# Destination group starts in their own buffer, with the window checks and the path flag spread over later trips of the source loop

A Trainium2 kernel in raw Bass, reviewed for correctness before it was run.

## The reference

~~~python
import numpy as np
import jax
import jax.numpy as jnp
def _softmax(x, axis=-1):
    return jax.nn.softmax(x, axis=axis)
def _gelu(x):
    return jax.nn.gelu(x, approximate=True)
def _silu(x):
    return jax.nn.silu(x)
def _sigmoid(x):
    return jax.nn.sigmoid(x)
def _layernorm(x, axis=-1, eps=1e-05):
    m = jnp.mean(x, axis=axis, keepdims=True)
    v = jnp.var(x, axis=axis, keepdims=True)
    return (x - m) / jnp.sqrt(v + eps)
def _scatter_add(tgt, idx, src, axis=0):
    return tgt.at[idx].add(src)
def _segment_sum(src, seg, n):
    return jax.ops.segment_sum(src, seg, n)
kernel_name = 'mk_gnn_preln_d2_gnn_r64_59b6d0'
def setup_inputs(seed: int=0):
    np.random.seed(seed)
    _w = jnp.asarray
    def _rec_inputs():
        import jax
        import jax.numpy as jnp
        _gk = jax.random.key(seed)
        x = -0.000202 + 1 * jax.random.normal(jax.random.fold_in(_gk, 1), (100000, 64), jnp.float32)
        src = jax.random.randint(jax.random.fold_in(_gk, 2), (50000,), 0, 100000, jnp.int32)
        dst = jax.random.randint(jax.random.fold_in(_gk, 3), (50000,), 0, 100000, jnp.int32)
        _o = jnp.argsort(dst, stable=True)
        src = src[_o]
        dst = dst[_o]
        edge_attr_32 = -5.16925e-05 + 1.00005 * jax.random.normal(jax.random.fold_in(_gk, 13), (50000, 32), jnp.float32)
        return (x, src, dst, edge_attr_32)
    x, src, dst, edge_attr_32 = _rec_inputs()
    def _L0_gnn_setup():
        import jax, jax.numpy as jnp
        import numpy as np
        N_NODES = 100000
        N_EDGES = 50000
        EDGE_OUT = 32
        HID = 128
        NODE_OUT = 64
        N_GRAPHS = 16
        key = jax.random.key(seed)
        ks = jax.random.split(key, 9)
        x = jax.random.normal(ks[0], (N_NODES, 64), dtype=jnp.float32)
        edge_index = jax.random.randint(ks[1], (2, N_EDGES), 0, N_NODES, dtype=jnp.int64)
        edge_attr = jax.random.normal(ks[2], (N_EDGES, EDGE_OUT), dtype=jnp.float32)
        u = jax.random.normal(ks[3], (N_GRAPHS, 1), dtype=jnp.float32)
        batch = jnp.sort(jax.random.randint(ks[4], (N_NODES,), 0, N_GRAPHS, dtype=jnp.int64))
        d_in = 3 * EDGE_OUT + 1
        W1 = jax.random.normal(ks[5], (d_in, HID), dtype=jnp.float32) / np.sqrt(d_in)
        b1 = jnp.zeros((HID,), dtype=jnp.float32)
        W2 = jax.random.normal(ks[6], (HID, NODE_OUT), dtype=jnp.float32) / np.sqrt(HID)
        b2 = jnp.zeros((NODE_OUT,), dtype=jnp.float32)
        return {'x': x, 'edge_index': edge_index, 'edge_attr': edge_attr, 'u': u, 'batch': batch, 'W1': W1, 'b1': b1, 'W2': W2, 'b2': b2}
    _L0_gnn_all = _L0_gnn_setup()
    _L0_gnn_in = {k: v for k, v in _L0_gnn_all.items() if k in ('u', 'W1', 'b1', 'W2', 'b2')}
    del _L0_gnn_all
    def _L1_gnn_setup():
        import jax, jax.numpy as jnp
        import numpy as np
        N_NODES = 100000
        key = jax.random.key(seed)
        k1, k2, k3, k4, k5 = jax.random.split(key, 5)
        feat = jax.random.normal(k1, (N_NODES, 64), dtype=jnp.float32)
        W = jax.random.normal(k2, (64, 64), dtype=jnp.float32) * 0.125
        b = jax.random.normal(k3, (64,), dtype=jnp.float32) * 0.01
        E = 25000
        src = jax.random.randint(k4, (E,), 0, N_NODES, dtype=jnp.int32)
        dst = jax.random.randint(k5, (E,), 0, N_NODES, dtype=jnp.int32)
        return {'feat': feat, 'W': W, 'b': b, 'src': src, 'dst': dst}
    _L1_gnn_all = _L1_gnn_setup()
    _L1_gnn_in = {k: v for k, v in _L1_gnn_all.items() if k in ('W', 'b')}
    del _L1_gnn_all
    return {'x': x, 'src': src, 'dst': dst, 'edge_attr_32': edge_attr_32, 'L0_gnn_u': _L0_gnn_in['u'], 'L0_gnn_W1': _L0_gnn_in['W1'], 'L0_gnn_b1': _L0_gnn_in['b1'], 'L0_gnn_W2': _L0_gnn_in['W2'], 'L0_gnn_b2': _L0_gnn_in['b2'], 'L1_gnn_W': _L1_gnn_in['W'], 'L1_gnn_b': _L1_gnn_in['b']}
def reference(x, src, dst, edge_attr_32, L0_gnn_u, L0_gnn_W1, L0_gnn_b1, L0_gnn_W2, L0_gnn_b2, L1_gnn_W, L1_gnn_b):
    import jax
    import jax.numpy as jnp
    def _L0_gnn_ref(x, edge_index, edge_attr, u, batch, W1, b1, W2, b2):
        import jax, jax.numpy as jnp
        import numpy as np
        N_NODES = 100000
        N_EDGES = 50000
        EDGE_OUT = 32
        HID = 128
        NODE_OUT = 64
        N_GRAPHS = 16
        N = x.shape[0]
        row = edge_index[0]
        seg_sum = jax.ops.segment_sum(edge_attr, row, num_segments=N)
        seg_max = jax.ops.segment_max(edge_attr, row, num_segments=N)
        cnt = jax.ops.segment_sum(jnp.ones((edge_attr.shape[0], 1), edge_attr.dtype), row, num_segments=N)
        seg_mean = seg_sum / jnp.maximum(cnt, 1.0)
        seg_max = jnp.where(cnt > 0, seg_max, 0.0)
        h = jnp.concatenate([seg_sum, seg_max, seg_mean, u[batch]], axis=1)
        h = jax.nn.relu(h @ W1 + b1)
        return h @ W2 + b2
    def _L1_gnn_ref(feat, W, b, src, dst):
        import jax, jax.numpy as jnp
        import numpy as np
        N_NODES = 100000
        agg = jax.ops.segment_sum(feat[src], dst, num_segments=feat.shape[0])
        h = agg @ W.T + b
        return jax.nn.relu(h)
    edge_index = jnp.stack([src, dst])
    batch0 = jnp.zeros((100000,), jnp.int32)
    h = jnp.maximum(_layernorm(x, axis=-1), 0.0)
    x = x + _L0_gnn_ref(h, edge_index, edge_attr_32, L0_gnn_u, batch0, L0_gnn_W1, L0_gnn_b1, L0_gnn_W2, L0_gnn_b2)
    h = jnp.maximum(_layernorm(x, axis=-1), 0.0)
    x = x + _L1_gnn_ref(h, L1_gnn_W, L1_gnn_b, src, dst)
    return x
_drawn_inputs = setup_inputs
def setup_inputs(seed=0):
    import zlib
    import numpy as np
    out = dict(_drawn_inputs(seed))
    spreads = {'L0_gnn_b1': (0.0, 0.1), 'L0_gnn_b2': (0.0, 0.1)}
    factors = {'L1_gnn_b': 8.0}
    for name, (base, spread) in spreads.items():
        noise = np.random.default_rng([zlib.crc32(name.encode()), seed]).standard_normal(out[name].shape)
        drawn = base * np.exp(spread * noise) if base else spread * noise
        out[name] = jnp.asarray(drawn.astype(out[name].dtype))
    for name, factor in factors.items():
        out[name] = (out[name] * factor).astype(out[name].dtype)
    return out
~~~

## The kernel before

This version passed the check below.

Parts that the change does not touch are left out, as marked.

~~~python
from contextlib import ExitStack
import concourse.bass as bass
from concourse import mybir
F32 = mybir.dt.float32
I32 = mybir.dt.int32
U32 = mybir.dt.uint32
U8 = mybir.dt.uint8
BF16 = mybir.dt.bfloat16
F16 = mybir.dt.float16
ALU = mybir.AluOpType
ACT = mybir.ActivationFunctionType
AX = mybir.AxisListType
P = 128
N = 100000
E = 50000
FE = 32
D = 64
HID = 128
EPS = 1e-5
COLS = 512
POS = P * COLS
BT = 4
BLK = BT * P
BLOCKS = -(-E // BLK)
PAIRS = BLOCKS // 2
STEP = 1024
UNIT = 128
PER = 8
WP = 112
CONST = (126, 127)
AHEAD = 1
REC = 66
KEY = 64
ROW = 4 * REC
GROUPS = 800
SPAN = 12
LAST = BLOCKS * PER
PAD = GROUPS * UNIT
DUMMY = STEP
ROWS = BLOCKS * STEP + DUMMY
HALF_E = E // 2
LOW = 15
SPLIT = 507 * P
LOW_TOP = SPLIT + 255
HIGH_ADD = 2 ** 16 + 256 - SPLIT
BIG = 3.4028e38
XRING = 8
HRING = 2
LEAD = 4
SP_LOADS = (6, 4)
RRING = 4
WRING = 4
ORING = 3
TAIL = 12
SRC_REC, SRC_WIN, SRC_HOT, SRC_EXP, SRC_ADD, SRC_PUT = 1, 3, 5, 6, 7, 9
DST_TAKE, DST_CONV, DST_REC, DST_WIN, DST_HOT, DST_EXP, DST_ADD, DST_PUT = 1, 2, 3, 6, 8, 9, 10, 12
assert BLOCKS % 2 == 0 and N <= BLOCKS * STEP and PAD % STEP == 0
assert HALF_E < 2 ** LOW and LOW_TOP < 255 * 256 and PAD + HIGH_ADD < 2 ** 17
assert BT * REC <= DUMMY // P * D
assert HRING * STEP <= SPAN * GROUPS // 2
def valid(n):
    return 0 <= n < BLOCKS
def build(nc, x, src, dst, edge_attr, u, W1, b1, W2, b2, W, b, out):
    T = nc.dram_tensor("node_table", [ROWS, D], F32).ap()
    rows_src = nc.dram_tensor("rows_src", [3, POS], F32).ap()
    rows_dst = nc.dram_tensor("rows_dst", [1, POS], F32).ap()
    recs = [nc.dram_tensor(f"records{s}", [(BLOCKS + 1) * BLK, REC], F32).ap() for s in range(2)]
    with ExitStack() as ctx:
        def sb(name, shape, dt=F32):
            return ctx.enter_context(nc.sbuf_tensor(name, shape, dt))
        def ps(name, shape):
            return ctx.enter_context(nc.psum_tensor(name, shape, F32))
        def sem(name):
            return ctx.enter_context(nc.semaphore(name))
# ... lines 75 to 93 left out
        node_of = sb("node_of", [P, STEP])
        base_i = sb("base_i", [P, GROUPS], I32)
        group_of = sb("group_of", [P, GROUPS], F16)
        span_f = sb("span_f", [P, SPAN])
        limit_i = sb("limit_i", [1, GROUPS], I32)
        limit = sb("limit", [1, GROUPS])
        pad_rec = sb("pad_rec", [P, DUMMY // P * D])
        w1_s = sb("w1_s", [96, HID])
# ... lines 102 to 131 left out
        ends = sb("ends", [P, COLS])
        side_out = sb("side_out", [P, 2])
        side_in = sb("side_in", [P, 2])
        row_f = sb("row_f", [1, P])
        rowmax = sb("rowmax", [P, 1])
        pmax = sb("pmax", [1, P + 1])
        carry_p = sb("carry_p", [P, 1])
        dn_f = sb("dn_f", [P, COLS])
        ds_f = sb("ds_f", [P, COLS])
        pair = sb("pair", [P, 2], I32)
        gi = [sb(f"gi{s}", [P, COLS], I32) for s in range(2)]
        share = sb("share", [P, COLS])
        sx = sb("sx", [P, COLS], I32)
        rn = [sb(f"rn{s}", [P, COLS]) for s in range(2)]
        low_node_i = sb("low_node_i", [P, 2], I32)
        low_node = sb("low_node", [P, 1])
        bound = sb("bound", [P, SPAN])
        bound_u = sb("bound_u", [P, SPAN])
        signs = sb("signs", [P, SPAN])
        less = sb("less", [P, SPAN + 1])
        in_group = sb("in_group", [P, SPAN], F16)
        shared = sb("shared", [P, SPAN * GROUPS], F16)
        above = shared[:, :].rearrange("p (k g) -> p k g", g=GROUPS)
        shared_f = shared[:, :].bitcast(F32)
        sign_out = sb("sign_out", [P, COLS])
        over = sb("over", [1, GROUPS])
        over2 = sb("over2", [1, GROUPS])
        start_row = [sb(f"start_row{s}", [1, GROUPS], I32) for s in range(2)]
        start_f = sb("start_f", [1, GROUPS])
        wrong = sb("wrong", [P, 6])
        wrong1 = sb("wrong1", [P, 1])
        fast = sb("fast", [1, 1], I32)
        xa = [sb(f"xa{b_}", [P, BT, D]) for b_ in range(XRING)]
        source_i = sb("source_i", [P, BT], I32)
        stage_i = sb("stage_i", [P, BT], I32)
        c_rows = [sb(f"c_rows{b_}", [96, 2 * BLK]) for b_ in range(2)]
        feats = [sb(f"feats{b_}", [96, BLK]) for b_ in range(2)]
        carry = sb("carry", [96, 1])
        hid = [sb(f"hid{b_}", [P, BLK]) for b_ in range(2)]
        dn_i, ds_i = hid[0][:, :].bitcast(I32), hid[1][:, :].bitcast(I32)
        rec = [sb(f"rec{b_}", [P, BT, REC]) for b_ in range(RRING)]
        win = [sb(f"win{b_}", [P, 8, REC]) for b_ in range(WRING)]
        hot0 = [sb(f"oneh{b_}", [P, PER, UNIT]) for b_ in range(HRING)]
        hot1 = [shared_f[:, STEP * b_:STEP * (b_ + 1)].rearrange("p (s n) -> p s n", n=UNIT) for b_ in range(HRING)]
        hots = (hot0, hot1)
        din = [sb(f"din{b_}", [P, 2, BLK]) for b_ in range(2)]
        dout = [sb(f"dout{b_}", [P, 2, BLK]) for b_ in range(ORING)]
        stat = [sb(f"stat{b_}", [P, BT, 6]) for b_ in range(2)]
        mv = [sb(f"mv{b_}", [P, BT, 2]) for b_ in range(2)]
        sd = [sb(f"sd{b_}", [P, BT]) for b_ in range(2)]
        rstd = [sb(f"rstd{b_}", [P, BT]) for b_ in range(2)]
        nmr = [sb(f"nmr{b_}", [P, BT]) for b_ in range(2)]
        hn = [sb(f"hn{b_}", [P, BT, D]) for b_ in range(2)]
        agg = [sb(f"agg{b_}", [P, 2 * P]) for b_ in range(2)]
        whole = sb("whole", [P, BT, D])
        gagg = sb("gagg", [D + 1, BLK])
        p_g = [ps(f"p_g{b_}", [P, BLK]) for b_ in range(2)]
        p_z = [ps(f"p_z{b_}", [P, BLK]) for b_ in range(2)]
        p_m = [ps(f"p_m{b_}", [P, BLK]) for b_ in range(2)]
# ... lines 191 to 297 left out
        def window_rows(side, at):
            return rec_bytes[side][bass.ds(at, WP * ROW)].rearrange("(p b) -> p b", b=ROW)
        left = N - (BLOCKS - 1) * STEP - 512
        def rec_rows(side, n):
            return recs[side][BLK * n:BLK * (n + 1), :].rearrange("(p t) r -> p (t r)", t=BT)
        @block.sync
        def _(sp):
# ... lines 305 to 341 left out
            def windows(side, m):
                g = BLOCKS * side + m
                starts = start_row[side][0:1, PER * m:PER * m + SP_LOADS[side]]
                _, at = nc.values_load_multi_w_load_instructions(starts, engines=[mybir.EngineType.SP], min_val=0, max_val=E * ROW,
                                                                 skip_runtime_bounds_check_because="each start is a count of rows, lowered to its limit on the chip")
                for n in range(AHEAD + 1) if m == 0 else [min(m + AHEAD, BLOCKS - 1)]:
                    stored = BLOCKS * side + n
                    sp.wait_ge(rec_out[stored % RRING], 16 * (stored // RRING + 1))
# ... lines 350 to 444 left out
        def _(pool):
# ... lines 446 to 459 left out
            pool.wait_ge(s_dpad, 1)
            g.iota(base_i[:, :], [[1, GROUPS]], base=0, channel_multiplier=0).then_inc(s_numbers, 1)
            pool.wait_ge(s_numbers, 1)
            g.iota(limit_i[:, :], [[BLK, GROUPS // PER], [0, PER]], base=(AHEAD + 1) * BLK - 2 * WP, channel_multiplier=0).then_inc(s_numbers, 1)
            pool.wait_ge(s_numbers, 2)
            g.iota(node_of_i[:, :], [[1, STEP]], base=0, channel_multiplier=0).then_inc(s_numbers, 1)
# ... lines 466 to 470 left out
            link(g.memset(one_b[:, :], 1.0))
            link(g.memset(wrong[:, :], 0.0))
            link(g.memset(pad_rec[:, :], -1.0))
            link(g.memset(gagg[D:D + 1, :], 1.0))
# ... lines 475 to 478 left out
            link(g.memset(less[:, 0:1], 0.0))
            g.affine_select(out=ident[:, :], in_=ident[:, :], compare_op=ALU.not_equal, fill=1.0, base=0,
                                 pattern=[[-1, P]], channel_multiplier=1).then_inc(s_const, 1)
            pool.wait_ge(s_const, 1)
            link(g.memset(shifted[:, :], 0.0))
            link(g.affine_select(out=shifted[:, :], in_=shifted[:, :], compare_op=ALU.not_equal, fill=1.0, base=1,
                                 pattern=[[-1, P + 2]], channel_multiplier=1))
            pool.wait_ge(s_bound, 1)
            pool.wait_ge(s_signs, SPAN)
            link(g.tensor_scalar(less[:, 1:SPAN + 1], signs[:, :], 0.5, COLS / 2, ALU.mult, ALU.add))
            link(g.tensor_tensor(in_group[:, :], less[:, 1:SPAN + 1], less[:, 0:SPAN], ALU.subtract))
            pool.wait_ge(s_steps, 2 * SPAN)
            pool.sem_inc(s_above, 1)
# ... lines 492 to 563 left out
        def _(act):
# ... lines 565 to 569 left out
                    last.then_inc(s_signs, 1)
                    signs_n[0] += 1
                    if k < SPAN - 1:
                        act.wait_ge(s_signs, signs_n[0])
            signs_n = [0]
            act.wait_ge(s_numbers, 3)
            s.copy(group_of[:, :], base_i[:, :]).then_inc(s_cast, 1)
            act.wait_ge(s_dpad, 1)
            act.wait_ge(s_dstl, 96)
            s.copy(dn_f[:, :], dn_i[:, :]).then_inc(s_dcast, 1)
            s.copy(ds_f[:, :], ds_i[:, :]).then_inc(s_dplane, 1)
            act.wait_ge(s_dcast, 1)
            act.wait_ge(s_bound, 1)
            count_below(dn_f)
            act.wait_ge(s_cast, 1)
            for k in range(SPAN):
                s.activation(above[:, k, :], group_of[:, :], ACT.Sign, bias=bound_u[:, k:k + 1], scale=-1.0).then_inc(s_steps, 1)
            act.wait_ge(s_steps, SPAN)
            for k in range(SPAN):
                s.activation(above[:, k, :], above[:, k, :], ACT.Relu, scale=-1.0).then_inc(s_steps, 1)
            s.activation(limit[:, :], limit_i[:, :], ACT.Copy, scale=float(ROW))
            s.copy(node_of[:, :], node_of_i[:, :]).then_inc(s_cast, 1)
            act.wait_ge(s_cast, 2)
            act.wait_ge(s_dturn, 1)
            for to, of in ((gi[1], p_z[0]), (rn[1], p_z[1])):
                last = s.copy(to[:, :].rearrange("c (n t) -> c t n", t=BT), of[:, :].rearrange("c (t n) -> c t n", n=P))
            last.then_inc(s_dcols, 1)
            act.wait_ge(s_base, 1)
            for h, row in enumerate(p_s[1]):
                last = s.copy(start_f[:, 400 * h:400 * (h + 1)], row[0:1, 0:400])
            last.then_inc(s_near, 1)
            act.wait_ge(s_wts, 1)
            for t in hot0:
                last = s.copy(t[96:P, :, :], ident[96:P, CONST[0]:CONST[0] + 1].unsqueeze(2).to_broadcast([P - 96, PER, UNIT]))
            last.then_inc(s_hot0, 1)
            act.wait_ge(s_hot0, 1)
            for r, t in enumerate(win):
                s.copy(t[96:P, :, 0:D], added_rows[96:P, :].unsqueeze(1).to_broadcast([P - 96, PER, D])).then_inc(s_preset, 1)
                act.wait_ge(s_preset, r + 1)
            def upper_windows(side, m):
                g = BLOCKS * side + m
                starts = start_row[side][0:1, PER * m + SP_LOADS[side]:PER * (m + 1)]
                _, at = nc.values_load_multi_w_load_instructions(starts, engines=[mybir.EngineType.Activation], min_val=0, max_val=E * ROW,
                                                                 skip_runtime_bounds_check_because="each start is a count of rows, lowered to its limit on the chip")
                for n in range(AHEAD + 1) if m == 0 else [min(m + AHEAD, BLOCKS - 1)]:
                    stored = BLOCKS * side + n
                    act.wait_ge(rec_out[stored % RRING], 16 * (stored // RRING + 1))
                if side == 1 and m < WRING or m >= BLOCKS - DST_WIN:
                    act.wait_ge(expanded, g - WRING + 1)
                for q in range(PER - SP_LOADS[side]):
                    s.dma_start(win[g % WRING][0:WP, SP_LOADS[side] + q, :].bitcast(U8), window_rows(side, at[q])).then_inc(win_in[g % WRING], 16)
            def load_rows(k):
                act.wait_ge(feats_ok, 2 * k - 2)
                for r in range(3):
                    s.dma_start(c_rows[k % 2][FE * r:FE * (r + 1), :], rows_src[r, 2 * BLK * k:2 * BLK * (k + 1)].partition_broadcast(FE)).then_inc(rows_in[k % 2], 16)
            def hidden(n):
                act.wait_ge(z_ok, n + 1)
                s.activation(hid[n % 2][:, :].rearrange("p (t n) -> p n t", n=P), p_z[n % 2][:, :].rearrange("p (n t) -> p n t", t=BT),
                             ACT.Relu, bias=bias_z[:, :]).then_inc(hid_ok, 1)
            def record(side, n):
                k = BLOCKS * side + n
                act.wait_ge(m_ok, k + 1)
                s.copy(rec[k % RRING][:, :, KEY], rn[side][:, BT * n:BT * (n + 1)])
                s.copy(rec[k % RRING][:, :, 0:D], delta(k)).then_inc(copied, 1)
            def store_rec(side, n):
                k = BLOCKS * side + n
                act.wait_ge(copied, k + 1)
                s.dma_start(rec_rows(side, n), rec[k % RRING][:, :, :].rearrange("p t r -> p (t r)")).then_inc(rec_out[k % RRING], 16)
            def from_columns(to, of):
                return s.copy(to[:, :].rearrange("c (n t) -> c t n", t=BT), of[:, :].rearrange("c (t n) -> c t n", n=P))
            act.wait_ge(s_pt[0], 15)
            from_columns(gi[0], p_t).then_inc(s_gi, 1)
# ... lines 642 to 649 left out
            for n in range(BLOCKS + SRC_WIN):
# ... lines 651 to 654 left out
                if n == 3:
                    act.wait_ge(s_base, 2)
                    for h, row in enumerate(p_s[0]):
                        last = s.copy(start_f[:, 400 * h:400 * (h + 1)], row[0:1, 0:400])
                    last.then_inc(s_near, 1)
                if valid(n - SRC_REC):
# ... lines 661 to 695 left out
        def _(dve):
# ... lines 697 to 725 left out
            def positions():
                v.tensor_copy(pos_f[:, :], pos_i[:, :])
                link(v.tensor_scalar(srcs_i[:, :], pos_i[:, :], DUMMY - 1, None, ALU.bitwise_and))
                link(v.tensor_scalar(dummy_f[:, :], srcs_i[:, :], float(BLOCKS * STEP), None, ALU.add))
                link(v.tensor_scalar(next_pos[:, :], pos_f[:, :], 1.0, None, ALU.add))
            def three_parts(row, at):
                link(v.tensor_copy(part_b[0][:, :], row[:, :]))
                link(v.tensor_tensor(part_f[0][:, :], row[:, :], part_b[0][:, :], ALU.subtract))
                link(v.tensor_copy(part_b[1][:, :], part_f[0][:, :]))
                link(v.tensor_tensor(part_f[1][:, :], part_f[0][:, :], part_b[1][:, :], ALU.subtract))
                link(v.tensor_scalar(part_f[1][:, :], part_f[1][:, :], ident[:, at + 2:at + 3], None, ALU.mult))
                link(v.scalar_tensor_tensor(part_f[2][:, :], part_b[1][:, :], ident[:, at + 1:at + 2], part_f[1][:, :], ALU.mult, ALU.add))
                link(v.scalar_tensor_tensor(part_f[1][:, :], part_b[0][:, :], ident[:, at + 0:at + 1], part_f[2][:, :], ALU.mult, ALU.add))
            def constant_c():
                three_parts(c_neg, 0)
                link(v.tensor_copy(nc3[:, :, :], part_f[1][:, :].unsqueeze(1).to_broadcast([P, BT, D])))
            def constant_rows():
                link(v.tensor_scalar(part_f[1][:, :], c_bc[:, :], ident[:, CONST[0]:CONST[0] + 1], None, ALU.mult))
                link(v.scalar_tensor_tensor(added_rows[:, :], b_bc[:, :], ident[:, CONST[1]:CONST[1] + 1], part_f[1][:, :], ALU.mult, ALU.add))
                v.tensor_copy(rowmax[:, :], eps_t[:, :]).then_inc(s_wts, 1)
            def bounds(first_node_i):
                link(v.tensor_scalar(low_node_i[:, 0:1], first_node_i, 7, None, ALU.logical_shift_right))
                link(v.tensor_copy(low_node[:, :], low_node_i[:, 0:1]))
                link(v.tensor_scalar(bound_u[:, :], span_f[:, :], low_node[:, 0:1], None, ALU.add))
                v.tensor_scalar(bound[:, :], bound_u[:, :], float(UNIT), UNIT / 2 - 0.5, ALU.mult, ALU.add).then_inc(s_bound, 1)
            def rows_above():
                for k in range(SPAN):
                    v.tensor_scalar(above[:, k, :], group_of[:, :], bound_u[:, k:k + 1], None, ALU.is_gt)
                dve.wait_ge(s_signs, SPAN * 2)
                link(v.tensor_scalar(less[:, 1:SPAN + 1], signs[:, :], 0.5, COLS / 2, ALU.mult, ALU.add))
                v.tensor_tensor(in_group[:, :], less[:, 1:SPAN + 1], less[:, 0:SPAN], ALU.subtract).then_inc(s_above, 1)
            def dst_group_starts():
                dve.wait_ge(s_near, 1)
                dve.wait_ge(s_cast, 2)
                v.scalar_tensor_tensor(start_row[1][:, :], start_f[:, :], float(ROW), limit[:, :], ALU.mult, ALU.min)
                v.scalar_tensor_tensor(over2[:, :], start_f[:, :], float(ROW), limit[:, :], ALU.mult, ALU.is_gt)
                link(v.tensor_tensor(over[:, 0:LAST], start_f[:, 1:LAST + 1], start_f[:, 0:LAST], ALU.subtract))
                link(v.scalar_tensor_tensor(over[:, 0:LAST], over[:, 0:LAST], float(WP), over2[:, 0:LAST], ALU.is_gt, ALU.add))
                link(v.reduce_sum(wrong[0:1, 1:2], over[:, 0:LAST], AX.X))
                link(v.tensor_scalar(wrong[0:1, 5:6], start_f[:, LAST:LAST + 1], float(E), None, ALU.not_equal))
            def group_starts():
                last = LAST
                dve.wait_ge(s_near, 2)
                v.scalar_tensor_tensor(start_row[0][:, :], start_f[:, :], float(ROW), limit[:, :], ALU.mult, ALU.min).then_inc(s_start, 1)
                link(v.scalar_tensor_tensor(over2[:, :], start_f[:, :], float(ROW), limit[:, :], ALU.mult, ALU.is_gt))
                link(v.tensor_tensor(over[:, 0:last], start_f[:, 1:last + 1], start_f[:, 0:last], ALU.subtract))
                link(v.scalar_tensor_tensor(over[:, 0:last], over[:, 0:last], float(WP), over2[:, 0:last], ALU.is_gt, ALU.add))
                v.reduce_sum(wrong[0:1, 0:1], over[:, 0:last], AX.X)
                link(v.tensor_scalar(wrong[0:1, 4:5], start_f[:, last:last + 1], float(E), None, ALU.not_equal))
            def beside_turn(t):
                if t == 0:
                    dve.wait_ge(s_const, 1)
                    dve.wait_ge(s_dstl, 96)
                    bounds(dn_i[:, 0:1])
                elif t == 1:
                    dve.wait_ge(s_dcast, 1)
                    link(v.tensor_tensor(ends[:, 1:COLS], dn_f[:, 1:COLS], dn_f[:, 0:COLS - 1], ALU.is_lt))
                elif t == 3:
                    link(v.reduce_sum(wrong[:, 2:3], ends[:, 1:COLS], AX.X))
                elif t == 6:
                    full = E // COLS
                    v.tensor_tensor(wrong[0:full, 3:4], pair[0:full, 1:2], pair[0:full, 0:1], ALU.is_lt)
                elif t == 4:
                    halves_first()
                elif t == 5:
                    row_of_empty()
                elif t == 7:
                    weights_turned()
                elif t == 8:
                    constant_c()
                elif t == 9:
                    constant_rows()
                elif t == 11:
                    positions()
# ... lines 800 to 804 left out
            def encode():
                v.tensor_scalar(td[:, :], node_i[:, :], 2.0, float(HIGH_ADD - LOW_TOP), ALU.mult, ALU.add)
                link(v.tensor_scalar(ka[:, :], node_i[:, :], -1.0, float(LOW_TOP), ALU.mult, ALU.add))
                link(v.scalar_tensor_tensor(tm[:, :], node_i[:, :], float(SPLIT), td[:, :], ALU.is_ge, ALU.mult))
                link(v.tensor_tensor(kb[:, :].bitcast(I32), ka[:, :], tm[:, :], ALU.add))
                link(v.scalar_tensor_tensor(ka[:, :].bitcast(I32), kb[:, :].bitcast(I32), LOW, low_i[:, :], ALU.logical_shift_left, ALU.bitwise_or))
# ... lines 811 to 817 left out
            def sort(to_turn, turned_by, beside=lambda t: None):
# ... lines 819 to 827 left out
                def exchange(view, arg, of=None, last=False):
# ... lines 829 to 833 left out
                    v.tensor_tensor(to_lo, lo, hi, ALU.max)
                    finish(v.tensor_tensor(to_hi, lo, hi, ALU.min), last)
                    keys.reverse()
                def exchange_halves(d, of=None, half_of=None, last=False, turned_next=False):
# ... lines 838 to 848 left out
                    step[0] += 1
                    v.tensor_tensor(apart, hlo, hhi, ALU.subtract).then_inc(s_v, 1)
                    v.tensor_tensor(to_lo, lo, hi, ALU.max)
                    v.tensor_tensor(to_hi, lo, hi, ALU.min)
                    dve.wait_ge(s_v, step[0])
                    link(v.tensor_tensor(first, first, apart, ALU.mult))
                    low_half = v.tensor_tensor(to_hlo, hhi, first, ALU.add)
                    if of is not None:
                        link(low_half)
                    finish(v.tensor_tensor(to_hhi, hlo, first, ALU.subtract), last)
                    keys.reverse()
                    half.reverse()
# ... lines 861 to 890 left out
            def decode(side):
                link(v.tensor_scalar(srcs_i[:, :], sorted_in[:, :].bitcast(I32), 2 ** LOW - 1, None, ALU.bitwise_and))
                link(v.scalar_tensor_tensor(gidx_f[:, :], half_a[:, :], float(HALF_E), srcs_i[:, :], ALU.mult, ALU.add))
                v.tensor_scalar(gidx_f[:, :], gidx_f[:, :], float(E - 1), None, ALU.min).then_inc(s_tt[side], 1)
                link(v.tensor_scalar(node_i[:, :].bitcast(U32), sorted_in[:, :].bitcast(U32), LOW, None, ALU.logical_shift_right))
                v.tensor_scalar(nodef[:, :], node_i[:, :], -1.0, float(LOW_TOP), ALU.mult, ALU.add)
                link(v.tensor_scalar(td[:, :], node_i[:, :], 2.0, -float(HIGH_ADD + LOW_TOP), ALU.mult, ALU.add))
                link(v.scalar_tensor_tensor(td[:, :], node_i[:, :], float(2 ** 16), td[:, :], ALU.is_ge, ALU.mult))
                link(v.tensor_tensor(nodef[:, :], nodef[:, :], td[:, :], ALU.add))
                v.tensor_scalar(side_out[:, 0:1], nodef[:, COLS - 1:COLS], 1.0, None, ALU.add)
# ... lines 901 to 904 left out
            def prepare(side, ka, kb):
# ... lines 906 to 910 left out
                if side == 0:
# ... lines 912 to 918 left out
                    v.tensor_tensor_scan(pmax[0:1, 1:P + 1], row_f[0:1, 0:P], row_f[0:1, 0:P], 0.0,
                                         ALU.max, ALU.max).then_inc(s_tt[side], 1)
                v.tensor_tensor(ends[:, 0:COLS - 1], nodef[:, 0:COLS - 1], nodef[:, 1:COLS], ALU.not_equal)
                link(v.tensor_tensor(ends[:, COLS - 1:COLS], nodef[:, COLS - 1:COLS], side_in[:, 1:2], ALU.not_equal))
                if side == 0:
                    dve.wait_ge(s_pt[side], 18)
# ... lines 925 to 929 left out
                    v.tensor_scalar(hb[:, :], ha[:, :], -1.0, 1.0, ALU.mult, ALU.add).then_inc(s_row, 1)
                link(v.tensor_tensor(ka[:, :], nodef[:, :], dummy_f[:, :], ALU.subtract))
                v.tensor_tensor(ka[:, :], ka[:, :], ends[:, :], ALU.mult)
                link(v.scalar_tensor_tensor(kb[:, :], nodef[:, :], 1.0, ends[:, :], ALU.add, ALU.mult))
# ... lines 934 to 953 left out
            def scans(n):
# ... lines 955 to 963 left out
                v.tensor_tensor_scan(f[64:96, :], c[64:96, at:at + BLK], p_g[n % 2][0:32, :], first[64:96],
                                     ALU.min, ALU.max).then_inc(feats_ok, 1)
            def onehots(side, m):
                k = BLOCKS * side + m
# ... lines 968 to 972 left out
                v.scalar_tensor_tensor(hots[side][m % HRING][0:WP, :, :],
                                       win[k % WRING][0:WP, :, KEY:KEY + 1].to_broadcast([WP, PER, UNIT]), -float(STEP * m),
                                       node_of[0:WP, :].rearrange("p (s n) -> p s n", n=UNIT), ALU.add, ALU.is_equal).then_inc(hot_ok, 1)
            def add_dense(side, m):
# ... lines 977 to 979 left out
                    if m == 2 * ringed[side]:
                        dve.wait_ge(tail_in, 16 * TAIL)
                    v.scalar_tensor_tensor(tail_of(m), p_e[side][m % len(p_e[side])][:, :].rearrange("p (s d) -> p s d", d=D), 0.0, tail_of(m),
                                           ALU.max, ALU.add).then_inc(added, 1)
                    return
                if b_ == 0:
                    dve.wait_ge(d_in[side][pair_ % 2], 16 * (pair_ // 2 + 1) + (16 if side == 0 and pair_ == PAIRS - 1 else 0))
                    if pair_ >= ORING:
                        dve.wait_ge(d_out[side][pair_ % ORING], 16 * (pair_ // ORING))
                to = p_e[side][m % len(p_e[side])]
                if side == 0:
                    ins = v.tensor_tensor(dout[pair_ % ORING][:, b_, :], to[:, :], din[pair_ % 2][:, b_, :], ALU.add)
                else:
                    ins = v.scalar_tensor_tensor(dout[pair_ % ORING][:, b_, :], to[:, :], 0.0, din[pair_ % 2][:, b_, :], ALU.max, ALU.add)
                ins.then_inc(added, 1)
            dve.wait_ge(s_cast, 2)
            dve.wait_ge(s_near, 1)
            dve.wait_ge(s_col, 1)
            scale_attr(0)
            scale_attr(1)
            for n in range(BLOCKS + SRC_ADD):
                if valid(n):
                    scans(n)
                if valid(n - SRC_ADD):
                    add_dense(0, n - SRC_ADD)
                if valid(n + 2):
                    scale_attr(n + 2)
                if valid(n - SRC_HOT):
                    onehots(0, n - SRC_HOT)
                if n == 0:
                    dst_group_starts()
                if n == 1:
                    rows_above()
                if n == 3:
                    group_starts()
                    v.reduce_sum(wrong1[:, :], wrong[:, :], AX.X).then_inc(s_wrong, 1)
                if n == 5:
                    dve.wait_ge(s_wsum, 1)
                    v.tensor_scalar(fast[:, :], p_u[0:1, COLS - 1:COLS], 0.0, None, ALU.is_equal).then_inc(s_fast, 1)
            dve.wait_ge(table_ok, 1)
            dve.wait_ge(s_fast, 1)
            links = step[0]
            with dve.If(dve.value_load(fast[0:1, 0:1], min_val=0, max_val=1)):
                def moments(n):
                    k = BLOCKS + n
                    dve.wait_ge(gathered[k % XRING], 16 * BT * (k // XRING + 1))
                    for t in range(BT):
                        last = v.bn_stats(stat[n % 2][:, t, :], xa[k % XRING][:, t, :])
                    last.then_inc(stat_ok, 1)
                    dve.wait_ge(stat_ok, n + 1)
                    for t in range(BT):
                        last = v.bn_aggr(mv[n % 2][:, t, :], stat[n % 2][:, t, :])
                    last.then_inc(var_ok, 1)
                def normalize(n):
                    dve.wait_ge(sd_ok, n + 1)
                    v.reciprocal(rstd[n % 2][:, :], sd[n % 2][:, :]).then_inc(rstd_ok, 1)
                    dve.wait_ge(rstd_ok, n + 1)
                    for t in range(BT):
                        last = v.tensor_scalar(hn[n % 2][:, t, :], xa[(BLOCKS + n) % XRING][:, t, :], mv[n % 2][:, t, 0:1], rstd[n % 2][:, t:t + 1],
                                               ALU.subtract, ALU.mult)
                    last.then_inc(h_ok, 1)
                for n in range(BLOCKS + DST_ADD):
                    if valid(n):
                        moments(n)
                    if valid(n - DST_HOT):
                        onehots(1, n - DST_HOT)
# ... lines 1046 to 1049 left out
            with dve.Else():
                step[0] = links
                dve.wait_ge(s_col, 2)
                def dense(side, row):
                    def step(n, parts=1):
                        dve.wait_ge(g_dense_in[side], 16 * (n + parts))
                        v.tensor_tensor(dout[0][:, 0, :].rearrange("p (q d) -> p q d", d=D),
                                        din[0][:, 0, :].rearrange("p (q d) -> p q d", d=D),
                                        row[:, :].unsqueeze(1).to_broadcast([P, 2 * BT, D]), ALU.add).then_inc(g_dense_ok[side], 1)
                        dve.wait_ge(g_dense_out[side], 16 * (n + 1))
                        v.tensor_copy(rowmax[:, :], eps_t[:, :])
# ... lines 1061 to 1083 left out
                with v.Fori(0, BLOCKS) as n:
# ... lines 1085 to 1106 left out
                    v.scalar_tensor_tensor(whole[:, :, :], p_m[0][:, 0:BT * D].rearrange("p (t d) -> p t d", d=D), 0.0,
                                           relub[:, :].unsqueeze(1).to_broadcast([P, BT, D]),
                                           ALU.max, ALU.subtract).then_inc(g_rec, 1)
                    dve.wait_ge(g_stored, 16 * (n + 1))
                    v.tensor_copy(rowmax[:, :], eps_t[:, :])
# ... lines 1112 to 1115 left out
        def _(pe):
# ... lines 1117 to 1127 left out
            def sum_starts(side, nth):
                pe.wait_ge(s_above, nth)
                for h, row in enumerate(p_s[side]):
                    for k in range(SPAN):
                        last = mm(row[0:1, 0:400], in_group[:, k:k + 1], above[:, k, 400 * h:400 * (h + 1)],
                                  start=k == 0, stop=k == SPAN - 1)
                last.then_inc(s_base, 1)
# ... lines 1135 to 1180 left out
                pe.wait_ge(feats_ok, n + 1)
                mm(p_z[n % 2][:, :], w1_s[:, :], feats[n % 2][:, :], start=True, stop=True).then_inc(z_ok, 1)
            def layer2(n):
                pe.wait_ge(hid_ok, n + 1)
                if n >= 1:
                    pe.wait_ge(copied, n)
                mm(p_m[0][:, 0:BT * D], one_b[0:3, :], nc3[0:3, :, :].rearrange("p q d -> p (q d)"), start=True, stop=False)
                for t in range(BT):
                    last = mm(p_m[0][:, D * t:D * (t + 1)], hid[n % 2][:, P * t:P * (t + 1)], w2_s[:, :], start=False, stop=t == BT - 1)
                last.then_inc(m_ok, 1)
            def expand(side, m):
                k = BLOCKS * side + m
                ring = p_e[side]
                to = ring[m % len(ring)]
                if side == 1 or m >= 2:
                    pe.wait_ge(added, max(k - len(ring) + 1, BLOCKS * side))
                stream(to, BLK)
                pe.wait_ge(hot_ok, k + 1)
                for s in range(PER):
                    last = mm(to[:, D * s:D * (s + 1)], hots[side][m % HRING][:, s, :], win[k % WRING][:, s, 0:D], start=True, stop=True)
                last.then_inc(expanded, 1)
            def stream(bank, width):
                mm(bank[:, 0:width], one[:, :], one[:, :].unsqueeze(1).to_broadcast([P, width // P, P]), start=True, stop=True)
            turn_attr(0)
            for n in range(BLOCKS + SRC_EXP):
                if valid(n + 1):
                    turn_attr(n + 1)
                if n == 2:
                    sum_starts(0, 2)
                if n == 5:
                    pe.wait_ge(s_wrong, 1)
                    mm(p_u[0:1, COLS - 1:COLS], wrong1[:, 0:1], one[:, 0:1], start=True, stop=True).then_inc(s_wsum, 1)
                if valid(n - SRC_EXP):
                    expand(0, n - SRC_EXP)
                if valid(n - 1):
                    layer2(n - 1)
                if valid(n):
                    layer1(n)
            pe.wait_ge(s_fast, 1)
            with pe.If(pe.value_load(fast[0:1, 0:1], min_val=0, max_val=1)):
                def turn_h(n):
                    pe.wait_ge(h_ok, n + 1)
                    for h in range(2):
                        last = tr(p_g[n % 2][:, P * h:P * (h + 1)], hn[n % 2][:, 2 * h:2 * h + 2, :].rearrange("p t d -> p (t d)"), ident[:, :])
                    last.then_inc(ht_ok, 1)
                def conv(n):
                    k = BLOCKS + n
                    pe.wait_ge(hts_ok, n + 1)
                    pe.wait_ge(copied, max(k - 1, BLOCKS))
                    for h in range(2):
                        last = mm(p_d[1][n % 2][:, P * h:P * (h + 1)], agg[n % 2][:, P * h:P * (h + 1)], wd[:, :, :].rearrange("p t d -> p (t d)"),
                                  start=True, stop=True)
                    last.then_inc(m_ok, 1)
                for n in range(BLOCKS + DST_EXP):
                    if valid(n - DST_EXP):
                        expand(1, n - DST_EXP)
                    if valid(n - DST_EXP) and valid(n - DST_EXP + 1):
                        pe.wait_ge(added, max(BLOCKS + n - DST_EXP + 1 - len(p_e[1]) + 1, BLOCKS))
                        stream(p_e[1][(n - DST_EXP + 1) % len(p_e[1])], BLK // 2)
# ... lines 1240 to 1259 left out
_INS = ['x', 'src', 'dst', 'edge_attr_32', 'L0_gnn_u', 'L0_gnn_W1', 'L0_gnn_b1', 'L0_gnn_W2', 'L0_gnn_b2',
        'L1_gnn_W', 'L1_gnn_b']
def kernel(**inputs):
# ... lines 1263 to 1268 left out
    for name in _INS:
        a = _np.ascontiguousarray(inputs[name])
        arrays[f"in_{name}_dram"] = a
        args.append(nc.dram_tensor(f"in_{name}_dram", a.shape, _mybir.dt.from_np(a.dtype), kind="ExternalInput").ap())
    args.append(nc.dram_tensor("out_dram", (ROWS, D), _mybir.dt.float32, kind="ExternalOutput").ap())
# ... lines 1274 to 1277 left out
~~~

## The change

The change takes work off the Vector engine in the first trips of the source loop, where the pipeline is still filling. The destination starts are copied into a buffer of their own, `near_f`, so they can be turned into `start_row[1]` at trip 10 without clashing with the source starts in `start_f`. `group_starts` keeps only the product that the window loads wait for. The range checks, the sum of `wrong` and the `fast` flag move to trips 13, 15 and 17, and TensorE's summing matmul moves to trip 17 to match.

~~~diff
--- before.py
+++ after.py
@@ -157,8 +157,9 @@
         over = sb("over", [1, GROUPS])
         over2 = sb("over2", [1, GROUPS])
         start_row = [sb(f"start_row{s}", [1, GROUPS], I32) for s in range(2)]
         start_f = sb("start_f", [1, GROUPS])
+        near_f = sb("near_f", [1, GROUPS])
         wrong = sb("wrong", [P, 6])
         wrong1 = sb("wrong1", [P, 1])
         fast = sb("fast", [1, 1], I32)
         xa = [sb(f"xa{b_}", [P, BT, D]) for b_ in range(XRING)]
@@ -595,9 +596,9 @@
                 last = s.copy(to[:, :].rearrange("c (n t) -> c t n", t=BT), of[:, :].rearrange("c (t n) -> c t n", n=P))
             last.then_inc(s_dcols, 1)
             act.wait_ge(s_base, 1)
             for h, row in enumerate(p_s[1]):
-                last = s.copy(start_f[:, 400 * h:400 * (h + 1)], row[0:1, 0:400])
+                last = s.copy(near_f[:, 400 * h:400 * (h + 1)], row[0:1, 0:400])
             last.then_inc(s_near, 1)
             act.wait_ge(s_wts, 1)
             for t in hot0:
                 last = s.copy(t[96:P, :, :], ident[96:P, CONST[0]:CONST[0] + 1].unsqueeze(2).to_broadcast([P - 96, PER, UNIT]))
@@ -756,18 +757,19 @@
                 v.tensor_tensor(in_group[:, :], less[:, 1:SPAN + 1], less[:, 0:SPAN], ALU.subtract).then_inc(s_above, 1)
             def dst_group_starts():
                 dve.wait_ge(s_near, 1)
                 dve.wait_ge(s_cast, 2)
-                v.scalar_tensor_tensor(start_row[1][:, :], start_f[:, :], float(ROW), limit[:, :], ALU.mult, ALU.min)
-                v.scalar_tensor_tensor(over2[:, :], start_f[:, :], float(ROW), limit[:, :], ALU.mult, ALU.is_gt)
-                link(v.tensor_tensor(over[:, 0:LAST], start_f[:, 1:LAST + 1], start_f[:, 0:LAST], ALU.subtract))
+                v.scalar_tensor_tensor(start_row[1][:, :], near_f[:, :], float(ROW), limit[:, :], ALU.mult, ALU.min)
+                v.scalar_tensor_tensor(over2[:, :], near_f[:, :], float(ROW), limit[:, :], ALU.mult, ALU.is_gt)
+                link(v.tensor_tensor(over[:, 0:LAST], near_f[:, 1:LAST + 1], near_f[:, 0:LAST], ALU.subtract))
                 link(v.scalar_tensor_tensor(over[:, 0:LAST], over[:, 0:LAST], float(WP), over2[:, 0:LAST], ALU.is_gt, ALU.add))
                 link(v.reduce_sum(wrong[0:1, 1:2], over[:, 0:LAST], AX.X))
-                link(v.tensor_scalar(wrong[0:1, 5:6], start_f[:, LAST:LAST + 1], float(E), None, ALU.not_equal))
+                link(v.tensor_scalar(wrong[0:1, 5:6], near_f[:, LAST:LAST + 1], float(E), None, ALU.not_equal))
             def group_starts():
-                last = LAST
                 dve.wait_ge(s_near, 2)
                 v.scalar_tensor_tensor(start_row[0][:, :], start_f[:, :], float(ROW), limit[:, :], ALU.mult, ALU.min).then_inc(s_start, 1)
+            def group_checks():
+                last = LAST
                 link(v.scalar_tensor_tensor(over2[:, :], start_f[:, :], float(ROW), limit[:, :], ALU.mult, ALU.is_gt))
                 link(v.tensor_tensor(over[:, 0:last], start_f[:, 1:last + 1], start_f[:, 0:last], ALU.subtract))
                 link(v.scalar_tensor_tensor(over[:, 0:last], over[:, 0:last], float(WP), over2[:, 0:last], ALU.is_gt, ALU.add))
                 v.reduce_sum(wrong[0:1, 0:1], over[:, 0:last], AX.X)
@@ -1005,16 +1007,19 @@
                 if valid(n + 2):
                     scale_attr(n + 2)
                 if valid(n - SRC_HOT):
                     onehots(0, n - SRC_HOT)
-                if n == 0:
-                    dst_group_starts()
                 if n == 1:
                     rows_above()
                 if n == 3:
                     group_starts()
+                if n == 10:
+                    dst_group_starts()
+                if n == 13:
+                    group_checks()
+                if n == 15:
                     v.reduce_sum(wrong1[:, :], wrong[:, :], AX.X).then_inc(s_wrong, 1)
-                if n == 5:
+                if n == 17:
                     dve.wait_ge(s_wsum, 1)
                     v.tensor_scalar(fast[:, :], p_u[0:1, COLS - 1:COLS], 0.0, None, ALU.is_equal).then_inc(s_fast, 1)
             dve.wait_ge(table_ok, 1)
             dve.wait_ge(s_fast, 1)
@@ -1206,9 +1211,9 @@
                 if valid(n + 1):
                     turn_attr(n + 1)
                 if n == 2:
                     sum_starts(0, 2)
-                if n == 5:
+                if n == 17:
                     pe.wait_ge(s_wrong, 1)
                     mm(p_u[0:1, COLS - 1:COLS], wrong1[:, 0:1], one[:, 0:1], start=True, stop=True).then_inc(s_wsum, 1)
                 if valid(n - SRC_EXP):
                     expand(0, n - SRC_EXP)
~~~

## The check

The check is the build for the chip, then a run in the instruction-level simulator with its race detector on. The run must end, and the outputs must be finite and agree with the reference within bounds. The ways it can end:

A. it passes
B. a data race: two accesses to the same memory (SBUF, PSUM or DRAM) that nothing orders, a PSUM bank conflict among them
C. a semaphore race: a wait that different increments can meet, or an increment or clear that is not ordered with a wait and can change what the wait sees
D. deadlock or hang: instructions wait on each other for ever, whether the build finds the cycle, the simulator stops, or the run times out
E. NaN or inf turns up in an output or on the way
F. wrong values: finite, but they differ from the reference by more than the check allows
G. a read of memory that was never written or still holds another tile's data, or an access out of bounds
H. the build refuses the kernel: no space, an operand or instruction that the hardware rules do not allow, or a check of the builder such as low-precision accumulation
I. the chip stops the program with an error

## The review, before the run

**Start buffers.** ACT writes `near_f` once before its loop and increments `s_near`. DVE waits `s_near` ≥ 1 before its loop and again in `dst_group_starts`. ACT writes `start_f` only at its trip 3, and `group_starts` waits `s_near` ≥ 2. `group_checks` reads it at trip 13 with no later writer shown. The old write-after-read hazard on `start_f` is gone. Safe.

**`over`, `over2`, `wrong`.** Trips 10 and 13 both use `over` and `over2` on DVE, and the dependent steps are linked. The unlinked `reduce_sum(wrong[0:1, 0:1] ...)` is followed by a linked instruction on the same in-order engine. All six columns of `wrong` are written before trip 15 sums them. Safe.

**`start_row[1]`.** It is written at DVE trip 10. Its readers are the side-1 window loads, which should sit behind `s_fast` (trip 17). `start_row[0]` still raises `s_start` at trip 3. Safe as far as shown.

**`rows_above`.** It overwrites `above`, `less` and `in_group` at trip 1. The waits ahead of the loop, `dve.wait_ge(s_cast, 2)` and `dve.wait_ge(s_near, 1)`, cover the earlier `sum_starts`. Losing `dst_group_starts` at trip 0 removes no needed ordering.

**Counts and deadlock.** `s_wrong`, `s_wsum` and `s_fast` each get one increment. PE trip 17 waits for DVE trip 15, which needs at most `expand(0, 8)` from PE trip 14. DVE trip 17 needs `expand(0, 10)` from PE trip 16, then `s_wsum` from the start of PE trip 17. No cycle.

**SBUF space.** `near_f` costs 3200 bytes on every partition. The visible tiles come to roughly 150 KiB, and many lines are hidden. `hot1` inside `shared` and `dn_i` inside `hid` suggest space is short, so a small risk remains.

**PSUM bank of `p_u`: the least trusted place.** Its definition is not shown. The Trainium skill's PSUM page gives eight banks of 512 fp32 columns per partition. The source loop fills `p_g` (two), `p_z` (two) and `p_m[0]`. That leaves `p_m[1]` and two others. `p_e[0]` needs at least two of these, and `layer2` using `p_m[0]` alone suggests that `p_m[1]` is in the ring as well. So `p_u` is probably a bank of `p_e[0]`.

The old placement fits that reading. PE trip 5 is the last trip before the first `expand`, because `SRC_EXP` is 6. If `p_u` is ring bank 1, its first `stream` comes at PE trip 7. That follows `layer1(6)`, which waits `feats_ok` ≥ 7, raised by DVE after the trip-5 read of `p_u`. So the old code was ordered.

At trip 17 the ring is in full use, and `expand` fills all 512 columns, column 511 included:

- **Ring of two, `p_u` is bank 1.** The matmul lands on the bank of `expand(0, 9)`. `add_dense(0, 9)` reads that bank at DVE trip 16, but `s_wrong` was raised at DVE trip 15, so nothing orders the two. Next, `expand(0, 11)` streams over the same bank once `added` ≥ 10 (DVE trip 16). The `fast` read comes at the end of DVE trip 17, so that pair is unordered too.
- **Ring of three, bank 1.** The matmul overwrites column 511 of `expand(0, 10)`, which `add_dense(0, 10)` reads at DVE trip 17.
- **Ring of three, bank 2.** `stream` in `expand(0, 11)` waits only for `added` ≥ 9, so it can overwrite the sum before `fast` is read.

`s_wsum` orders the matmul before the read of `fast`. No semaphore holds the next `expand` behind that read. Under this reading the race detector should stop at a PE write against a DVE read of one bank. A wrong `fast` might only select the slow path, so a finite wrong result is less likely to be seen first. If `p_u` is instead a bank outside the ring, the change is clean.

Chances: A 28%, B 56%, C 2%, D 3%, E 1%, F 3%, G 1%, H 5%, I 1%.

Forecast: B

## The result

The version failed with a data race.

~~~text
PsumBankConflict: PSUM bank conflict (core 0): DVE READ(p_u) and the earlier PE WRITE(p_u) both use PSUM bank 7, partitions 0-31, and nothing orders them: the earlier instruction is PE instruction #420 and engine DVE is only synchronized with PE instructions through #411. Two engines may not access one 2048-byte PSUM bank within the same 32-partition quadrant at the same time, reads included and whether or not their bytes overlap (here partitions 0-127 on PE and 0-0 on DVE): the bank is one single-ported RAM per partition and the hardware does not arbitrate. On trn2 the NEFF runs to completion and NRT reports TRAINIUM_NC_ERROR_TYPE_PSUM_COLLISION (NRT_EXEC_COMPLETED_WITH_ERR, code 1004), a colliding read can return corrupted data and a colliding Activation or DVE write is mostly dropped; measured for every pairing of a PE write, an Activation read or write and a DVE read or write in one block, clean across quadrants and across banks. Order the two with a semaphore wait, or put them on different banks. (neuron-cc's scheduler fences such pairs, in a pass concourse does not run; Tile serializes the accesses to each PSUM bank.)
Prior Instruction I-16846 :  PE Matmult out=[dt.float32@p_u_set+448:[[512, 128], [1, 64]]] in=[dt.float32@win3_set+462:[[528, 128], [1, 64]], dt.float32@oneh1_set+896:[[1024, 128], [1, 128]]] start_tensor_calc=True stop_tensor_calc=True tile_size=(128, 128) tile_position=(0, 0)  update:S[expanded]++1
Current Instruction I-12357 : DVE TensorScalarPtr wait:S[wrong_summed]>=1 out=[dt.int32@fast_set:[[1, 1], [1, 1]]] in=[dt.float32@p_u_set+511:[[512, 1], [1, 1]], 0] op0=AluOpType.is_equal reverse0=False op1=AluOpType.bypass reverse1=False apply_transpose=False is_tensor_scalar_addr=False is_scalar_tensor_tensor=False is_tensor_tensor_scan=False negate_second_output=False  update:S[choice_made]++1
~~~

## The repair

A later version passed the same check. Against the failing version:

~~~diff
--- before.py
+++ after.py
@@ -1014,19 +1014,19 @@
                     group_starts()
                 if n == 10:
                     dst_group_starts()
                 if n == 13:
                     group_checks()
                 if n == 15:
                     v.reduce_sum(wrong1[:, :], wrong[:, :], AX.X).then_inc(s_wrong, 1)
                 if n == 17:
                     dve.wait_ge(s_wsum, 1)
-                    v.tensor_scalar(fast[:, :], p_u[0:1, COLS - 1:COLS], 0.0, None, ALU.is_equal).then_inc(s_fast, 1)
+                    v.tensor_scalar(fast[:, :], p_m[1][0:1, 0:1], 0.0, None, ALU.is_equal).then_inc(s_fast, 1)
             dve.wait_ge(table_ok, 1)
             dve.wait_ge(s_fast, 1)
             links = step[0]
             with dve.If(dve.value_load(fast[0:1, 0:1], min_val=0, max_val=1)):
                 def moments(n):
                     k = BLOCKS + n
                     dve.wait_ge(gathered[k % XRING], 16 * BT * (k // XRING + 1))
                     for t in range(BT):
                         last = v.bn_stats(stat[n % 2][:, t, :], xa[k % XRING][:, t, :])
@@ -1208,19 +1208,19 @@
                 mm(bank[:, 0:width], one[:, :], one[:, :].unsqueeze(1).to_broadcast([P, width // P, P]), start=True, stop=True)
             turn_attr(0)
             for n in range(BLOCKS + SRC_EXP):
                 if valid(n + 1):
                     turn_attr(n + 1)
                 if n == 2:
                     sum_starts(0, 2)
                 if n == 17:
                     pe.wait_ge(s_wrong, 1)
-                    mm(p_u[0:1, COLS - 1:COLS], wrong1[:, 0:1], one[:, 0:1], start=True, stop=True).then_inc(s_wsum, 1)
+                    mm(p_m[1][0:1, 0:1], wrong1[:, 0:1], one[:, 0:1], start=True, stop=True).then_inc(s_wsum, 1)
                 if valid(n - SRC_EXP):
                     expand(0, n - SRC_EXP)
                 if valid(n - 1):
                     layer2(n - 1)
                 if valid(n):
                     layer1(n)
             pe.wait_ge(s_fast, 1)
             with pe.If(pe.value_load(fast[0:1, 0:1], min_val=0, max_val=1)):
                 def turn_h(n):
~~~

## Which parts matter

Each of these was run through the same check:

- only the part of the repair at lines 1023 to 1023 (from `v.tensor_scalar(fast[:, :], p_u[0:1, COLS - 1:COLS], 0.0, None, ALU.is`) of the failing version: passed the check
- only the part of the repair at lines 1217 to 1217 (from `mm(p_u[0:1, COLS - 1:COLS], wrong1[:, 0:1], one[:, 0:1], start=True, s`) of the failing version: failed with a data race, as before

## Why

**The fault.** The change moves the summing matmul and the read of its result from trip 5 to trip 17. It leaves both on column 511 of `p_u`, through `mm(p_u[0:1, COLS - 1:COLS], wrong1[:, 0:1], one[:, 0:1], start=True, stop=True).then_inc(s_wsum, 1)` and the read into `fast`. The tool shows an expansion matmul writing `p_u`, so that bank also belongs to the ring `p_e[0]`.

**Which expansion.** The tool prints `win3` and `oneh1`, so m % 4 = 3 and m is odd. PE trip 17 issues the sum, then `expand(0, 11)`, since `SRC_EXP` is 6 and 17 − 6 = 11. Here 11 % 4 = 3 and 11 % 2 = 1.

The PE numbers agree. If the sum is #411, then one `stream` matmul and eight expansion matmuls end at #420. The printed output offset 448 is `D * s` for s = 7, the eighth, and it carries the `expanded` increment.

**Why nothing orders the pair.** DVE waits on `s_wsum` (printed as `wrong_summed`), which covers PE only up to the sum.

In the other direction, with a ring of two, `expand(0, 11)` waits for `added` ≥ 10 and `hot_ok` ≥ 12. `add_dense(0, 9)` and `onehots(0, 11)` meet both in DVE trip 16. The `fast` read is at the end of DVE trip 17. PE may therefore write bank 7 while DVE reads it, and may replace column 511 first, because the stream and the s = 7 matmul both cover that column.

At trip 5 this did not arise, because no expansion on `p_u` could have started before the read. With a ring of two the first one on `p_u` is `expand(0, 1)` at PE trip 7. It comes after `layer1(6)`, whose `feats_ok` ≥ 7 is raised after DVE's trip 5.

**The repair.** Both lines move to `p_m[1][0:1, 0:1]`. In the printed source loop `layer2` writes only `p_m[0]`, and after the loop PE waits for `s_fast`. The sum, `s_wsum` and the read then form a complete chain on a bank the expansions do not reuse. The two lines together are a cure.

**The halves.** Line 1023 alone passed. It takes the DVE read off `p_u`, which is what the tool objected to. It also makes `fast` come from a word the sum does not write, so the path no longer depends on `wrong`. That half removes the conflict that was reported, but it loses the value.

Line 1217 alone failed as before, because DVE still read `p_u`. It is not what removes the report, but it is what makes `fast` meaningful again.

The pass of line 1023 alone also shows that the sum's own write into `p_u` at trip 17 drew no complaint against the `add_dense` reads. `near_f`, `group_checks` and the other trip numbers stay in the repaired version and have no part in the fault.

**Not settled.** The definitions of `p_u` and `p_e` are left out. A ring of two fits the counts and the eight banks, but is inferred. What `p_m[1][0:1, 0:1]` held in the half repair, and which path that run took, is not shown. Nor is the value the failing version would have read.

## On a chip

It can do harm on a chip: the Trainium skill's PSUM page says a TensorE write and a VectorE read of one bank and quadrant at the same time are not arbitrated, end with status 1004 and can return wrong data. By the code, even without a same-cycle collision, `expand(0, 11)` could replace column 511 before the read, so `fast` would be chosen from the wrong number. What the outputs would then be is not shown.

## The review in hindsight

The forecast was right, and the step that decided it names the reported pair: "`expand(0, 11)` streams over the same bank once `added` ≥ 10 (DVE trip 16). The `fast` read comes at the end of DVE trip 17, so that pair is unordered too." It came from inferring the use of the bank from the old placement just before the first `expand`, then counting both engines to trip 17.

Two side claims do not hold up. For the sum against `add_dense(0, 9)` the review said "nothing orders the two". The run of line 1023 alone kept the sum on `p_u` and passed, so that pair drew no report. A likely reason is `turn_attr(18)` at the start of PE trip 17, if it waits for `scale_attr(18)`, which follows `add_dense(0, 9)` in DVE trip 16. The body that would show this is left out, so "unordered in the lines shown" was as far as the claim could go.

The guess that `p_m[1]` was in the ring is also contradicted, because the repair puts the sum there and passes.

## What to carry to other kernels

When a use of a shared PSUM bank moves to a later trip, list every other user of that bank at the new trip and the trips beside it and check that a semaphore orders each pair that is on two different engines, both before the write and after the last read. A semaphore from producer to reader does not hold back the producer's next write to the same bank. When only half of a repair passes, check that the value read is still the value produced: a read from another address can remove the conflict and lose the data with it.
